# A change to a kernel

A Trainium2 kernel in raw Bass. Each change is traced through the code before it is run; then its result is given, and at the end why.

## The inputs

From the reference program:

~~~python
kernel_name = 'mk_gnn_ffn_d1_gnn_r32_81eb0f'
~~~

The reference program's inputs, by name, type and shape:

~~~text
x: float32 [3125, 256]
src: int32 [53125]
dst: int32 [53125]
edge_weight: float32 [53125]
L0_gnn_c1_w1: float32 [256, 256]
L0_gnn_c1_b1: float32 [256]
L0_gnn_c1_w2: float32 [256, 256]
L0_gnn_c1_b2: float32 [256]
L0_gnn_c1_g: float32 [256]
L0_gnn_c1_b: float32 [256]
L0_gnn_bn1_g: float32 [256]
L0_gnn_bn1_b: float32 [256]
L0_gnn_c2_w1: float32 [256, 256]
L0_gnn_c2_b1: float32 [256]
L0_gnn_c2_w2: float32 [256, 256]
L0_gnn_c2_b2: float32 [256]
L0_gnn_c2_g: float32 [256]
L0_gnn_c2_b: float32 [256]
L0_gnn_bn2_g: float32 [256]
L0_gnn_bn2_b: float32 [256]
L0_ffn_gate_w: float32 [256, 8]
L0_ffn_gate_b: float32 [8]
L0_ffn_w1: float32 [8, 256, 1024]
L0_ffn_b1: float32 [8, 1024]
L0_ffn_w2: float32 [8, 1024, 256]
L0_ffn_b2: float32 [8, 256]
~~~

## The kernel

This version passes the check below. Parts that the changes do not touch are left out, as marked.

~~~python
from contextlib import ExitStack
import numpy as np
import concourse.bass as bass
from concourse import mybir
F32 = mybir.dt.float32
F32R = mybir.dt.float32r
I32 = mybir.dt.int32
U32 = mybir.dt.uint32
ALU = mybir.AluOpType
ACT = mybir.ActivationFunctionType
AX_X = mybir.AxisListType.X
P = 128
EPS = 1e-5
FLT_MAX = float(np.finfo(np.float32).max)
NAN_TO_NUM_INF = 1e4
def gnn_moe_program(nc, x, src, dst, ew, conv, gate_w, gate_b, w1, b1, w2, b2, out):
    N, D = x.shape
    (E,) = src.shape
    NE, _, F = w1.shape
    H = D // P
    TILES = -(-N // P)
    TAIL = N - (TILES - 1) * P
    NPAD = TILES * P
    CHUNKS = -(-E // P)
    GROUPS = -(-CHUNKS // P)
    CROSS = TILES - 1
    BLOCK = 8
    GROUP = 4
    BODY = 2 * BLOCK
    ITER = CHUNKS // BODY
    BLOCKS = CHUNKS // BLOCK
    NGROUP = CHUNKS // GROUP
    XGROUP = CROSS // GROUP
    assert CROSS <= 24 and 96 + CHUNKS <= 512
    assert CHUNKS % BODY == 0 and CROSS % GROUP == 0 and H == 2
    NB = -(-N // 512)
    EARLY = [-(-(CHUNKS * 512 * (j + 1) // N + 8 + GROUP) // BODY) for j in range(NB)]
    EARLY = [i for i in EARLY if i <= ITER - 3]
    FT = F // P
    CAP = max(1, -(-5 * N // (4 * NE)))
    USED = CAP + CAP % 2
    ESLOT = 512
    ST = ESLOT // P
    ROW = 2 * D + 2
    FAR = 1 << 20
    assert CAP <= ESLOT and ST == 4 and NE % 2 == 0 and NE >= 6
    XG = [(0, 4), (4, 10), (10, 16), (16, 22), (22, TILES)]
    h_dram = [nc.dram_tensor(f"h{l}", (N, D), F32, kind="Internal").ap() for l in range(2)]
    ebuf = nc.dram_tensor("expert_rows", (NE * ESLOT, ROW), F32, kind="Internal").ap()
    with ExitStack() as ctx:
        def sb(name, shape, dt=F32):
            return ctx.enter_context(nc.sbuf_tensor(name, shape, dt))
        def sem(name):
            return ctx.enter_context(nc.semaphore(name))
        rows = sb("rows", [P, TILES, ROW])
        msgs = sb("msgs", [P, BODY, D])
        S = sb("S", [P, 2 * GROUP, P])
# ... lines 58 to 62 left out
        offs_f = sb("offs_f", [1, CHUNKS])
        offs = sb("offs", [1, CHUNKS], I32)
        late_f = sb("late_f", [1, NB + 1])
# ... lines 66 to 72 left out
        upper = sb("upper", [P, P])
        ones = sb("ones", [P, P])
# ... lines 75 to 79 left out
        gb = sb("gb", [P, NE])
# ... lines 81 to 86 left out
        sq = sb("sq", [P, TILES])
        rs = sb("rs", [P, TILES])
        warm = sb("warm", [P, 1])
        nmr = sb("nmr", [P, TILES])
        bst = sb("bst", [P, H, NB, 6])
# ... lines 92 to 95 left out
        bsc = sb("bsc", [P, H])
# ... lines 97 to 99 left out
        rank = sb("rank", [P, NE])
        base_i = sb("base_i", [P, NE], I32)
        base = sb("base", [P, NE])
        r1 = sb("r1", [P, TILES])
        r2 = sb("r2", [P, TILES])
        r3 = sb("r3", [P, TILES])
        r4 = sb("r4", [P, TILES])
        tok_i = sb("tok_i", [P, TILES], I32)
        tok_f = sb("tok_f", [P, TILES])
        slot_i = sb("slot_i", [P, TILES], I32)
        with ExitStack() as gnn:
            xnT = gnn.enter_context(nc.sbuf_tensor("xnT", [P, H, NPAD], F32))
            aggT = gnn.enter_context(nc.sbuf_tensor("aggT", [P, H, NPAD + P], F32))
            zT = gnn.enter_context(nc.sbuf_tensor("zT", [P, H, NPAD], F32))
# ... lines 114 to 118 left out
        GE = GROUPS * P
# ... lines 120 to 127 left out
        lg, ex, hot, tot, cum = (
            xnT[:, 1, NPAD - (k + 1) * TILES * NE:NPAD - k * TILES * NE].rearrange("p (t e) -> p t e", e=NE) for k in range(5))
        flat = rows[:, :, :].rearrange("p t r -> p (t r)")
        REST = ROW - D
# ... lines 132 to 138 left out
        bank = [ctx.enter_context(nc.psum_tensor(f"bank{i}", [P, 512], F32)) for i in range(8)]
# ... lines 140 to 144 left out
        consts = sem("consts")
# ... lines 146 to 149 left out
        dve_chain = sem("dve_chain")
# ... lines 151 to 163 left out
        tr_out = sem("tr_out")
# ... lines 165 to 184 left out
        act_in = sem("act_in")
        res_mul = sem("res_mul")
        pe_back = sem("pe_back")
        x1_ready = sem("x1_ready")
        pe_gate = sem("pe_gate")
        lg_ready = sem("lg_ready")
        exp_done = sem("exp_done")
        hot_ready = sem("hot_ready")
        pe_rank = sem("pe_rank")
        slots_ready = sem("slots_ready")
# ... lines 195 to 221 left out
        def expert_bias(i, k, f):
            return cols[:, bass.ds(i * (2 * FT) + (k * FT + f), 1)]
        B2, G, B, BNG, BNB = range(5)
        VEC = NE * FT
        def vec(l, which, h=None):
            c = VEC + (l * 5 + which) * H
            return cols[:, c:c + H] if h is None else cols[:, c + h:c + h + 1]
        PAIRS = [(2 * j, min(2, TILES - 2 * j)) for j in range(-(-TILES // 2))]
        NP = len(PAIRS)
        EDGES_AT = 3
        WIDTH = [min(512, N - 512 * j) for j in range(NB)]
        ZEROED = 2 * GROUP
        ACC = ZEROED + CHUNKS
        T_BANKS = ((6, 7), (5, 6, 7))
        H_BANKS = (4, 5, 0, 1)
        BACK_BANKS = (0, 1, 3, 4)
        STORES = len(XG) + 1
# ... lines 239 to 242 left out
        def experts(eng, one):
            one(0, 0, True, False)
            one(0, 1, False, False)
            with eng.Fori(1, NE // 2 - 1, 1) as i:
                for k in range(2):
                    one(i, k, False, False)
            one(NE // 2 - 1, 0, False, False)
            one(NE // 2 - 1, 1, False, True)
# ... lines 251 to 253 left out
            def load_x(g):
                a, b = XG[g]
                if b == TILES:
                    sp.wait_ge(tail_zero, 1)
                    sp.dma_start(rows[0:TAIL, TILES - 1, D:2 * D], x[(TILES - 1) * P:, :]).then_inc(x_in[g], 16)
                    b -= 1
                sp.dma_start(rows[:, a:b, D:2 * D], xt[:, a:b, :]).then_inc(x_in[g], 16)
# ... lines 261 to 317 left out
        def _(pool):
            nc.gpsimd.memset(metaI[:, 0, GROUPS - 1, :], 0).then_inc(meta_zero, 1)
            nc.gpsimd.memset(metaI[:, 1, GROUPS - 1, :], NPAD + P).then_inc(meta_zero, 1)
            nc.gpsimd.memset(metaF[:, 2, GROUPS - 1, :], 0.0).then_inc(meta_zero, 1)
            nc.gpsimd.memset(colsrc, 0.0).then_inc(meta_zero, 1)
            nc.gpsimd.iota(iota_i[:, :], [[1, P]], base=0, channel_multiplier=0).then_inc(consts, 1)
            nc.gpsimd.iota(bound_i[:, :], [[P, CROSS]], base=P, channel_multiplier=0).then_inc(consts, 1)
            nc.gpsimd.iota(rank_i[:, :], [[-1, NE]], base=NE, channel_multiplier=0).then_inc(consts, 1)
            nc.gpsimd.iota(base_i[:, :], [[ESLOT, NE]], base=0, channel_multiplier=0).then_inc(consts, 1)
            nc.gpsimd.iota(tok_i[:, :], [[P, TILES]], base=0, channel_multiplier=1).then_inc(consts, 1)
            nc.gpsimd.memset(ident[:, :], 0.0).then_inc(consts, 1)
            nc.gpsimd.memset(upper[:, :], 1.0).then_inc(consts, 1)
            nc.gpsimd.memset(ones[:, :], 1.0).then_inc(consts, 1)
            pool.wait_ge(consts, 8)
            nc.gpsimd.affine_select(out=ident[:, :], in_=ident[:, :], compare_op=ALU.not_equal, fill=1.0, base=0,
                                    pattern=[[-1, P]], channel_multiplier=1).then_inc(consts, 1)
# ... lines 334 to 384 left out
            pool.wait_ge(slots_ready, 1)
            for t in range(TILES):
                nc.gpsimd.indirect_dma_start(
# ... lines 388 to 410 left out
        def _(pe):
            pe.wait_ge(consts, 10)
            def rows_to_T(n, j):
                t, w = PAIRS[j]
                pe.wait_ge(rows_norm, n * TILES + t + w)
                B = T_BANKS[n]
                if j >= len(B):
                    pe.wait_ge(tr_out, n * NP + j + 1 - len(B))
                for h in range(H):
                    for k in range(w):
                        mm = nc.tensor.transpose(bank[B[j % len(B)]][:, h * 256 + k * P:h * 256 + (k + 1) * P],
                                                 rows[:, t + k, h * P:(h + 1) * P], ident[:, :])
                mm.then_inc(pe_tr, 1)
            def h_rows(l, j):
# ... lines 425 to 427 left out
                else:
                    pe.wait_ge(act_in, min(NB, -(-(t + w) * P // 512)) * H)
                if l == 0 and j == 2:
                    pe.wait_ge(metaE_done, 3)
                if j >= len(H_BANKS):
                    pe.wait_ge(h_sum, l * NP + j + 1 - len(H_BANKS))
                for k in range(w):
                    o = bank[H_BANKS[j % 4]][:, k * D:(k + 1) * D]
# ... lines 436 to 438 left out
            def z_blocks(first, end):
                for n in range(first * H, end * H):
                    j, fo = divmod(n, H)
                    if n >= 4:
                        pe.wait_ge(z_out, l * NB * H + n - 3)
                    for h in range(H):
                        mm = nc.tensor.matmul(bank[4 + n % 4][:, 0:WIDTH[j]], wc[:, l, 1, h, fo * P:(fo + 1) * P],
                                              aggT[:, h, 512 * j:512 * j + WIDTH[j]], start=(h == 0), stop=(h == H - 1))
                    mm.then_inc(pe_z, 1)
            def edges_to_partitions():
                pe.wait_ge(meta_rel, 1)
                for k in range(3):
                    for g in range(GROUPS):
                        a = relT[:, g, :] if k == 1 else metaF[:, k, g, :]
                        mm = nc.tensor.transpose(bank[k][:, g * P:(g + 1) * P], a, ident[:, :])
                mm.then_inc(p_ready, 1)
                for k in range(3):
                    for g in range(GROUPS):
                        a = farW[:, g, :] if k == 2 else metaF[:, k, g, :]
                        nc.tensor.matmul(bank[3][:, k * 32:k * 32 + CROSS], a, pick[:, g, :], start=(g == 0), stop=(g == GROUPS - 1))
                for g in range(GROUPS):
                    nc.tensor.matmul(bank[3][0:1, 24:25], nfar[:, g:g + 1], ones[:, 0:1], start=(g == 0), stop=(g == GROUPS - 1))
                for g in range(GROUPS):
                    mm = nc.tensor.matmul(bank[3][0:1, 96 + g * P:min(96 + (g + 1) * P, 512)], metaF[:, 1, g, 0:1],
                                          ident[:, 0:min(P, CHUNKS - g * P)], start=True, stop=True)
                mm.then_inc(pe_meta, 1)
# ... lines 465 to 479 left out
            for l in range(2):
# ... lines 481 to 516 left out
                z_blocks(len(EARLY), NB)
                pe.wait_ge(z_out, (l + 1) * NB * H)
            for j, (t, w) in enumerate(PAIRS):
                need = min(NB, -(-(t + w) * P // 512))
                pe.wait_ge(act_in, (NB + need) * H)
                if j >= 4:
                    pe.wait_ge(x1_ready, j - 3)
                for k in range(w):
                    for h in range(H):
                        mm = nc.tensor.transpose(bank[BACK_BANKS[j % 4]][:, k * D + h * P:k * D + (h + 1) * P],
                                                 zT[:, h, (t + k) * P:(t + k + 1) * P], ident[:, :])
                mm.then_inc(pe_back, 1)
            for j in range(NP + 2):
                if j < NP:
# ... lines 531 to 533 left out
                j -= 2
                t, w = PAIRS[j]
                pe.wait_ge(tr_out, NP + j + 1)
                for k in range(w):
                    o = bank[2][:, (t + k) * NE:(t + k + 1) * NE]
                    for h in range(H):
                        mm = nc.tensor.matmul(o, aggT[:, h, (t + k) * P:(t + k + 1) * P], gw[:, h, :], start=(h == 0), stop=(h == H - 1))
            mm.then_inc(pe_gate, 1)
            pe.wait_ge(hot_ready, 1)
            hots = hot[:, :, :].rearrange("p t e -> p (t e)")
            nc.tensor.matmul(bank[3][:, 0:TILES * NE], upper[:, :], hots, start=True, stop=True)
            nc.tensor.matmul(bank[4][:, 0:TILES * NE], ones[:, :], hots, start=True, stop=True).then_inc(pe_rank, 1)
            def expert_in(k, loads):
                pe.wait_ge(erow_in[k], loads)
                for h in range(H):
                    for s in range(ST):
                        mm = nc.tensor.transpose(bank[h][:, s * P:(s + 1) * P], erow[k][:, s, h * P:(h + 1) * P], ident[:, :])
                mm.then_inc(pe_in, 1)
# ... lines 552 to 584 left out
        def _(act):
            def layernorm_sqrt(n, g):
                a, b = XG[g]
                act.wait_ge(var_ready, n * len(XG) + g + 1)
                nc.scalar.activation(sq[:, a:b], sd[:, a:b], ACT.Sqrt).then_inc(sqrt_done, 1)
            def T_out(n, to, j):
                t, w = PAIRS[j]
                act.wait_ge(pe_tr, n * NP + j + 1)
                nc.scalar.copy(to[:, :, t * P:(t + w) * P],
                               bank[T_BANKS[n][j % len(T_BANKS[n])]][:, :].rearrange("p (h n) -> p h n", h=H)[:, :, 0:w * P]).then_inc(tr_out, 1)
            def h_rows_out(l, j):
                t, w = PAIRS[j]
                act.wait_ge(h_sum, l * NP + j + 1)
                nc.scalar.activation(rows[:, t:t + w, 0:D], rows[:, t:t + w, 0:D], ACT.Relu).then_inc(h_out, 1)
            def z_out_blocks(first, end):
                for n in range(first * H, end * H):
                    j, fo = divmod(n, H)
                    act.wait_ge(pe_z, l * NB * H + n + 1)
                    nc.scalar.activation(zT[:, fo, 512 * j:512 * j + WIDTH[j]], bank[4 + n % 4][:, 0:WIDTH[j]], ACT.Identity,
                                         bias=vec(l, B2, fo)).then_inc(z_out, 1)
            def norm_pairs(n, each):
                layernorm_sqrt(n, 0)
                for g, (a, b) in enumerate(XG):
                    act.wait_ge(norm_coef, n * len(XG) + g + 1)
                    for j in range(a // 2, -(-b // 2)):
                        if j == -(-b // 2) - 1:
                            if g + 1 < len(XG):
                                layernorm_sqrt(n, g + 1)
                            elif n:
                                nc.scalar.activation(warm[:, :], sq[:, 0:1], ACT.Exp)
                        for t in range(2 * j, min(2 * j + 2, b)):
                            nc.scalar.activation(rows[:, t, 0:D], rows[:, t, D:2 * D], ACT.Identity, bias=nmr[:, t:t + 1],
                                                 scale=rs[:, t:t + 1]).then_inc(rows_norm, 1)
                        each(j)
            def stage(b, c0):
                nc.scalar.copy(idx_now[:, b, :], metaE[:, 0, bass.ds(c0, BLOCK)])
                nc.scalar.copy(relw_now[:, b, :, :], metaE[:, 1:3, bass.ds(c0, BLOCK)]).then_inc(staged, 1)
# ... lines 622 to 646 left out
            for l in range(2):
# ... lines 648 to 654 left out
                for n, (a, b) in enumerate(zip([0] + ends, ends + [ITER - 1])):
                    with act.Fori(a, b, 1) as i:
                        for k in range(2):
                            act.wait_ge(acc_done, i * BODY + (l * ACC + ZEROED + (k + 1) * BLOCK))
                            stage(k, i * BODY + (k + 2) * BLOCK)
                    if n < len(EARLY):
                        with act.If(late == 0):
                            z_out_blocks(n, n + 1)
# ... lines 663 to 667 left out
                for k in range(2):
# ... lines 669 to 671 left out
                    for n in range(NB * H):
                        j, fo = divmod(n, H)
                        a = zT[:, fo, 512 * j:512 * j + WIDTH[j]]
                        if k == 0:
                            nc.scalar.activation(a, a, ACT.Relu, bias=bof[:, fo:fo + 1], scale=bsc[:, fo:fo + 1]).then_inc(y_out, 1)
                        elif l == 0:
                            nc.scalar.activation(a, a, ACT.Relu, bias=bof[:, fo:fo + 1], scale=bsc[:, fo:fo + 1]).then_inc(act_in, 1)
                        else:
                            act.wait_ge(res_mul, n + 1)
                            nc.scalar.activation(a, a, ACT.Relu, bias=bof[:, fo:fo + 1]).then_inc(act_in, 1)
            act.wait_ge(h_stored, 16 * STORES * 2)
            norm_pairs(1, lambda j: T_out(1, aggT, j - 2) if j >= 2 else None)
            for j in range(NP - 2, NP):
                T_out(1, aggT, j)
            act.wait_ge(lg_ready, 1)
            nc.scalar.activation(ex[:, :, :], lg[:, :, :], ACT.Exp).then_inc(exp_done, 1)
            act.wait_ge(slots_ready, 1)
# ... lines 689 to 692 left out
            def in_high(count):
                act.wait_ge(pe_in, count)
                for h in range(H):
                    nc.scalar.copy(inh[:, h, :], bank[h][:, 0:USED]).then_inc(inh_done, 1)
# ... lines 697 to 716 left out
        def _(dve):
            chain = [0]
            def then(ins):
                chain[0] += 1
                ins.then_inc(dve_chain, 1)
                dve.wait_ge(dve_chain, chain[0])
            def layernorm(n, g, arrived):
                a, b = XG[g]
                for t in range(a, b):
                    arrived(t)
                    c = nc.vector.bn_stats(st[:, t, :], rows[:, t, D:2 * D])
                then(c)
                for t in range(a, b):
                    c = nc.vector.bn_aggr(mv[:, t, :], st[:, t, :])
                then(c)
                nc.vector.tensor_scalar(sd[:, a:b], mv[:, a:b, 1], EPS, None, ALU.add).then_inc(var_ready, 1)
            def layernorm_coef(n, g):
                a, b = XG[g]
                dve.wait_ge(sqrt_done, n * len(XG) + g + 1)
                then(nc.vector.reciprocal(rs[:, a:b], sq[:, a:b]))
                nc.vector.scalar_tensor_tensor(out=nmr[:, a:b], in0=mv[:, a:b, 0], scalar=-1.0, in1=rs[:, a:b],
                                               op0=ALU.mult, op1=ALU.mult).then_inc(norm_coef, 1)
            def h_plus_bias(l, j):
                t, w = PAIRS[j]
                dve.wait_ge(pe_h, l * NP + j + 1)
                nc.vector.tensor_tensor(rows[:, t:t + w, 0:D], bank[H_BANKS[j % 4]][:, 0:w * D].rearrange("p (t d) -> p t d", t=w),
                                        b1row[:, l:l + 1, :].broadcast_to([P, w, D]), ALU.add).then_inc(h_sum, 1)
            nc.vector.memset(rows[:, TILES - 1, D:2 * D], 0.0).then_inc(tail_zero, 1)
            def edges_prepared():
# ... lines 746 to 751 left out
                then(nc.vector.tensor_copy(bound[:, :], bound_i[:, :]))
                dve.wait_ge(meta_f, 1)
# ... lines 754 to 765 left out
            def edges_placed():
                dve.wait_ge(pe_meta, 1)
                nc.vector.tensor_copy(idx_x[:, :], bank[3][:, 0:CROSS])
                nc.vector.tensor_tensor(metaX[:, 1, :], bank[3][:, 32:32 + CROSS], bound[:, :], ALU.subtract)
                nc.vector.tensor_copy(metaX[:, 2, :], bank[3][:, 64:64 + CROSS])
                nc.vector.tensor_copy(late_f[:, NB:], bank[3][0:1, 24:25])
                nc.vector.tensor_copy(offs[:, :], bank[3][0:1, 96:96 + CHUNKS])
                nc.vector.tensor_copy(offs_f[:, :], bank[3][0:1, 96:96 + CHUNKS]).then_inc(metaE_done, 1)
            def x_arrived(t):
                g = next(g for g, (a, b) in enumerate(XG) if a <= t < b)
                if XG[g][0] == t:
                    dve.wait_ge(x_in[g], 32 if XG[g][1] == TILES else 16)
# ... lines 778 to 794 left out
            for j, i in enumerate(EARLY):
                c = nc.vector.tensor_scalar(late_f[:, j:j + 1], offs_f[:, i * BODY - GROUP:i * BODY - GROUP + 1], 512.0 * (j + 1), None, ALU.is_lt)
            then(c)
            then(nc.vector.tensor_reduce(late_f[:, 0:1], late_f[:, :], AX_X, ALU.add))
            nc.vector.tensor_copy(late_i[:, :], late_f[:, 0:1]).then_inc(late_ready, 1)
            dve.wait_ge(late_ready, 1)
            late = dve.value_load(late_i[0:1, 0:1], min_val=0, max_val=E + NB)
            def build_S(half, q):
                b, c0 = (q // 2) % 2, (q % 2) * GROUP
                for k in range(GROUP):
                    c = nc.vector.tensor_scalar(S[:, half * GROUP + k, :], iota_f[:, :], relw_now[:, b, 0, c0 + k:c0 + k + 1],
                                                relw_now[:, b, 1, c0 + k:c0 + k + 1], ALU.is_equal, ALU.mult)
                c.then_inc(s_ready, 1)
            def stats(n):
                j, fo = divmod(n, H)
                return nc.vector.bn_stats(bst[:, fo, j, :], zT[:, fo, 512 * j:512 * j + WIDTH[j]])
            def z_stats(n):
                dve.wait_ge(z_out, l * NB * H + n + 1)
                return stats(n)
            for l in range(2):
# ... lines 815 to 822 left out
                for n, (a, b) in enumerate(zip([0] + ends, ends + [ITER])):
                    with dve.Fori(a, b, 1) as i:
                        for q in range(4):
# ... lines 826 to 833 left out
                            for k in range(GROUP):
                                dve.wait_ge(acc_done, i * BODY + (l * ACC + ZEROED + q * GROUP + k))
                                a = aggT[:, :, bass.ds(at[k], P)]
                                o = bank[2 * (q % 2) + k // 2][:, (k % 2) * 256:(k % 2 + 1) * 256].rearrange("p (h n) -> p h n", h=H)
                                nc.vector.tensor_tensor(a, a, o, ALU.add).then_inc(acc_done, 1)
                    if n < len(EARLY):
                        with dve.If(late == 0):
                            for k in range(n * H, (n + 1) * H):
                                z_stats(k)
# ... lines 843 to 860 left out
                for k in range(2):
# ... lines 862 to 875 left out
                    then(nc.vector.tensor_tensor(bms[:, :], bmv[:, :, 0], bsc[:, :], ALU.mult))
                    nc.vector.tensor_tensor(bof[:, :], vec(l, (B, BNB)[k]), bms[:, :], ALU.subtract).then_inc(coef_ready, 1)
            dve.wait_ge(coef_ready, 4)
            for n in range(NB * H):
                j, fo = divmod(n, H)
                a = zT[:, fo, 512 * j:512 * j + WIDTH[j]]
                nc.vector.scalar_tensor_tensor(out=a, in0=a, scalar=bsc[:, fo:fo + 1], in1=xnT[:, fo, 512 * j:512 * j + WIDTH[j]],
                                               op0=ALU.mult, op1=ALU.add).then_inc(res_mul, 1)
            done = 0
            for g, (a, b) in enumerate(XG):
# ... lines 886 to 890 left out
                done = -(-b // 2)
                layernorm(1, g, lambda t: dve.wait_ge(x1_ready, t // 2 + 1))
                if g:
                    layernorm_coef(1, g - 1)
            layernorm_coef(1, len(XG) - 1)
            dve.wait_ge(pe_gate, 1)
            L = bank[2][:, 0:TILES * NE].rearrange("p (t e) -> p t e", e=NE)
            def wide(a):
                return a[:, :].rearrange("p (t o) -> p t o", o=1).broadcast_to([P, TILES, NE])
            def each(a):
                return a[:, :].rearrange("p (o e) -> p o e", o=1).broadcast_to([P, TILES, NE])
            then(nc.vector.tensor_tensor(lg[:, :, :], L, each(gb), ALU.add))
            then(nc.vector.tensor_reduce(r1[:, :], lg[:, :, :], AX_X, ALU.max))
            nc.vector.tensor_tensor(lg[:, :, :], lg[:, :, :], wide(r1), ALU.subtract).then_inc(lg_ready, 1)
            dve.wait_ge(exp_done, 1)
            nc.vector.tensor_reduce(r1[:, :], ex[:, :, :], AX_X, ALU.max)
            then(nc.vector.tensor_reduce(r2[:, :], ex[:, :, :], AX_X, ALU.add))
            then(nc.vector.reciprocal(r3[:, :], r2[:, :]))
            nc.vector.tensor_tensor(rows[:, :, 2 * D + 1], r1[:, :], r3[:, :], ALU.mult)
            then(nc.vector.tensor_tensor(hot[:, :, :], ex[:, :, :], wide(r1), ALU.is_equal))
            then(nc.vector.tensor_tensor(hot[:, :, :], hot[:, :, :], each(rank), ALU.mult))
            then(nc.vector.tensor_reduce(r2[:, :], hot[:, :, :], AX_X, ALU.max))
            then(nc.vector.tensor_tensor(hot[:, :, :], hot[:, :, :], wide(r2), ALU.is_equal))
            then(nc.vector.tensor_scalar(r3[:, :], tok_f[:, :], float(N), None, ALU.is_lt))
            nc.vector.tensor_tensor(hot[:, :, :], hot[:, :, :], wide(r3), ALU.mult).then_inc(hot_ready, 1)
            dve.wait_ge(pe_rank, 1)
            then(nc.vector.tensor_copy(tot[:, :, :].rearrange("p t e -> p (t e)"), bank[4][:, 0:TILES * NE]))
            nc.vector.memset(cum[:, 0, :], 0.0)
            then(nc.vector.tensor_copy(cum[:, 1:, :], tot[:, :TILES - 1, :]))
            a, b, step = cum, tot, 1
            while step < TILES:
                nc.vector.tensor_copy(b[:, 0:step, :], a[:, 0:step, :])
                then(nc.vector.tensor_tensor(b[:, step:, :], a[:, step:, :], a[:, :TILES - step, :], ALU.add))
                a, b, step = b, a, 2 * step
            before = a
            then(nc.vector.tensor_tensor(cum[:, :, :], before[:, :, :], bank[3][:, 0:TILES * NE].rearrange("p (t e) -> p t e", e=NE), ALU.add))
            nc.vector.tensor_tensor(tot[:, :, :], hot[:, :, :], each(base), ALU.mult)
            then(nc.vector.tensor_tensor(cum[:, :, :], cum[:, :, :], hot[:, :, :], ALU.mult))
            nc.vector.tensor_reduce(r1[:, :], cum[:, :, :], AX_X, ALU.add)
            then(nc.vector.tensor_reduce(r2[:, :], tot[:, :, :], AX_X, ALU.add))
            nc.vector.tensor_scalar(r4[:, :], r1[:, :], float(CAP), float(FAR), ALU.is_gt, ALU.mult)
            then(nc.vector.scalar_tensor_tensor(out=r2[:, :], in0=r1[:, :], scalar=-1.0, in1=r2[:, :], op0=ALU.add, op1=ALU.add))
            nc.vector.tensor_scalar(r3[:, :], r3[:, :], -float(FAR), float(FAR), ALU.mult, ALU.add)
            then(nc.vector.tensor_tensor(r2[:, :], r2[:, :], r4[:, :], ALU.add))
            nc.vector.tensor_tensor(slot_i[:, :], r2[:, :], r3[:, :], ALU.add).then_inc(slots_ready, 1)
            for part in (hidh, hidl):
                for f in range(FT):
                    nc.vector.tensor_scalar(part[:, f, USED:], iota_f[:, 0:ESLOT - USED], 0.0, None, ALU.mult).then_inc(pads_done, 1)
            dve.wait_ge(w1h_done, 1)
            nc.vector.tensor_tensor(w1l[:, :, :], we1[:, :, :], w1h[:, :, :].bitcast(F32), ALU.subtract).then_inc(w1l_done, 1)
            dve.wait_ge(w2h_done, 1)
            nc.vector.tensor_tensor(w2l[:, :, :], we2[:, :, :], w2h[:, :, :].bitcast(F32), ALU.subtract).then_inc(w2l_done, 1)
            def in_low(count):
                for h in range(H):
                    dve.wait_ge(inh_done, count - H + h + 1)
                    nc.vector.tensor_tensor(inl[:, h, :], bank[h][:, 0:USED], inh[:, h, :].bitcast(F32), ALU.subtract).then_inc(inl_done, 1)
# ... lines 947 to 991 left out
_INS = ["x", "src", "dst", "edge_weight"] + [f"L0_gnn_{k}" for k in (
# ... lines 993 to 995 left out
def build(nc, ap, out):
    conv = []
    for l in (1, 2):
        c = {k: ap[f"L0_gnn_c{l}_{k}"] for k in ("w1", "b1", "w2", "b2", "g", "b")}
        c["bng"], c["bnb"] = ap[f"L0_gnn_bn{l}_g"], ap[f"L0_gnn_bn{l}_b"]
        conv.append(c)
    f = {k: ap[f"L0_ffn_{k}"] for k in ("gate_w", "gate_b", "w1", "b1", "w2", "b2")}
    gnn_moe_program(nc, ap["x"], ap["src"], ap["dst"], ap["edge_weight"], conv, f["gate_w"], f["gate_b"],
                    f["w1"], f["b1"], f["w2"], f["b2"], out)
def kernel(**inputs):
# ... lines 1006 to 1010 left out
    for name in _INS:
        a = _np.ascontiguousarray(inputs[name])
        arrays[f"in_{name}"] = a
        aps[name] = nc.dram_tensor(f"in_{name}", a.shape, mybir.dt.from_np(a.dtype), kind="ExternalInput").ap()
    out = nc.dram_tensor("out_x", arrays["in_x"].shape, F32, kind="ExternalOutput").ap()
# ... lines 1016 to 1019 left out
~~~

## The check

Each version is built for the chip and then run in the instruction-level simulator with its race detector on. The run must end, and the outputs must be finite and agree with the reference within bounds. A version can fail by a data race, a semaphore race, a deadlock, NaN or inf, wrong values, a read of memory that it has not written, or a refusal by the build. The simulator fills memory that was never written with NaN and refuses most reads of bytes that still belong to an earlier tile.

## Change 1, to the kernel above

~~~diff
--- before.py
+++ after.py
@@ -33,9 +33,18 @@
     XGROUP = CROSS // GROUP
     assert CROSS <= 24 and 96 + CHUNKS <= 512
     assert CHUNKS % BODY == 0 and CROSS % GROUP == 0 and H == 2
-    NB = -(-N // 512)
-    EARLY = [-(-(CHUNKS * 512 * (j + 1) // N + 8 + GROUP) // BODY) for j in range(NB)]
-    EARLY = [i for i in EARLY if i <= ITER - 3]
+    def chunks_by(node):
+        return -(-CHUNKS * node // N) + 8 + GROUP
+    START, EARLY = [0], []
+    while chunks_by(START[-1] + 512) <= (ITER - 2) * BODY:
+        START.append(START[-1] + 512)
+        EARLY.append(-(-chunks_by(START[-1]) // BODY))
+    more = ((ITER - 2) * BODY - 8 - GROUP - 1) * N // CHUNKS
+    if more > START[-1]:
+        START.append(more)
+        EARLY.append(ITER - 2)
+    START += list(range(START[-1] + 512, N, 512)) + [N]
+    NB = len(START) - 1
     FT = F // P
     CAP = max(1, -(-5 * N // (4 * NE)))
     USED = CAP + CAP % 2
@@ -86,7 +95,6 @@
         sd = sb("sd", [P, TILES])
         sq = sb("sq", [P, TILES])
         rs = sb("rs", [P, TILES])
-        warm = sb("warm", [P, 1])
         nmr = sb("nmr", [P, TILES])
         bst = sb("bst", [P, H, NB, 6])
         bmv = sb("bmv", [P, H, 2])
@@ -100,6 +108,11 @@
         rank = sb("rank", [P, NE])
         base_i = sb("base_i", [P, NE], I32)
         base = sb("base", [P, NE])
+        keep = sb("keep", [P, NE, 14])
+        invalid = sb("invalid", [P, TILES])
+        valid = sb("valid", [P, 1])
+        keep1 = sb("keep1", [P, NE, TILES - 14])
+        carry = sb("carry", [P, NE])
         r1 = sb("r1", [P, TILES])
         r2 = sb("r2", [P, TILES])
         r3 = sb("r3", [P, TILES])
@@ -125,8 +138,15 @@
             for k in range(2))
         farW = edges[:, 7 * GE:8 * GE].rearrange("p (g e) -> p g e", e=P)
         far = edges[:, 8 * GE:9 * GE].rearrange("p (g e) -> p g e", e=P)
-        lg, ex, hot, tot, cum = (
-            xnT[:, 1, NPAD - (k + 1) * TILES * NE:NPAD - k * TILES * NE].rearrange("p (t e) -> p t e", e=NE) for k in range(5))
+        PARTS = [(0, 14), (14, TILES)]
+        at = [0]
+        def tables(a, b):
+            t = []
+            for _ in range(6):
+                at[0] += NE * (b - a)
+                t.append(xnT[:, 1, NPAD - at[0]:NPAD - at[0] + NE * (b - a)].rearrange("p (e t) -> p e t", e=NE))
+            return t
+        gate_tables = [tables(a, b) for a, b in PARTS]
         flat = rows[:, :, :].rearrange("p t r -> p (t r)")
         REST = ROW - D
         erow, erest = ([flat[:, a + i * ST * w:a + (i + 1) * ST * w].rearrange("p (s r) -> p s r", s=ST) for i in range(2)]
@@ -136,6 +156,7 @@
         yo = msgs[:, 0:ST, :]
         hidf = msgs[:, ST:, :].rearrange("p j d -> p (j d)")[:, 0:4 * USED].rearrange("p (i s) -> p i s", i=4)
         fill = we1[:, 0, 0:ROW]
+        keeps = [k[:, :, :].rearrange("p e t -> p (e t)") for k in (keep, keep1)]
         bank = [ctx.enter_context(nc.psum_tensor(f"bank{i}", [P, 512], F32)) for i in range(8)]
         x_in = [sem(f"x_in{g}") for g in range(len(XG))]
         meta_zero = sem("meta_zero")
@@ -229,7 +250,9 @@
         PAIRS = [(2 * j, min(2, TILES - 2 * j)) for j in range(-(-TILES // 2))]
         NP = len(PAIRS)
         EDGES_AT = 3
-        WIDTH = [min(512, N - 512 * j) for j in range(NB)]
+        WIDTH = [b - a for a, b in zip(START, START[1:])]
+        def blocks_to(tile):
+            return sum(a < tile * P for a in START[:-1])
         ZEROED = 2 * GROUP
         ACC = ZEROED + CHUNKS
         T_BANKS = ((6, 7), (5, 6, 7))
@@ -323,7 +346,7 @@
             nc.gpsimd.iota(iota_i[:, :], [[1, P]], base=0, channel_multiplier=0).then_inc(consts, 1)
             nc.gpsimd.iota(bound_i[:, :], [[P, CROSS]], base=P, channel_multiplier=0).then_inc(consts, 1)
             nc.gpsimd.iota(rank_i[:, :], [[-1, NE]], base=NE, channel_multiplier=0).then_inc(consts, 1)
-            nc.gpsimd.iota(base_i[:, :], [[ESLOT, NE]], base=0, channel_multiplier=0).then_inc(consts, 1)
+            nc.gpsimd.iota(base_i[:, :], [[ESLOT, NE]], base=-1, channel_multiplier=0).then_inc(consts, 1)
             nc.gpsimd.iota(tok_i[:, :], [[P, TILES]], base=0, channel_multiplier=1).then_inc(consts, 1)
             nc.gpsimd.memset(ident[:, :], 0.0).then_inc(consts, 1)
             nc.gpsimd.memset(upper[:, :], 1.0).then_inc(consts, 1)
@@ -382,8 +405,10 @@
                         if u % GROUP == GROUP - 1:
                             pool.wait_ge(x_got, 16 * (l * CROSS + u + 1))
             pool.wait_ge(filled, 16 * NE * ST)
-            pool.wait_ge(slots_ready, 1)
             for t in range(TILES):
+                for p, (a, b) in enumerate(PARTS):
+                    if t == a:
+                        pool.wait_ge(slots_ready, p + 1)
                 nc.gpsimd.indirect_dma_start(
                     out=ebuf, out_offset=bass.IndirectOffsetOnAxis(ap=slot_i[:, t:t + 1], axis=0),
                     in_=rows[:, t, :], in_offset=None, bounds_check=NE * ESLOT - 1, oob_is_err=False,
@@ -426,7 +451,7 @@
                 if l == 0:
                     pe.wait_ge(tr_out, j + 1)
                 else:
-                    pe.wait_ge(act_in, min(NB, -(-(t + w) * P // 512)) * H)
+                    pe.wait_ge(act_in, blocks_to(t + w) * H)
                 if l == 0 and j == 2:
                     pe.wait_ge(metaE_done, 3)
                 if j >= len(H_BANKS):
@@ -443,7 +468,7 @@
                         pe.wait_ge(z_out, l * NB * H + n - 3)
                     for h in range(H):
                         mm = nc.tensor.matmul(bank[4 + n % 4][:, 0:WIDTH[j]], wc[:, l, 1, h, fo * P:(fo + 1) * P],
-                                              aggT[:, h, 512 * j:512 * j + WIDTH[j]], start=(h == 0), stop=(h == H - 1))
+                                              aggT[:, h, START[j]:START[j + 1]], start=(h == 0), stop=(h == H - 1))
                     mm.then_inc(pe_z, 1)
             def edges_to_partitions():
                 pe.wait_ge(meta_rel, 1)
@@ -517,8 +542,7 @@
                 z_blocks(len(EARLY), NB)
                 pe.wait_ge(z_out, (l + 1) * NB * H)
             for j, (t, w) in enumerate(PAIRS):
-                need = min(NB, -(-(t + w) * P // 512))
-                pe.wait_ge(act_in, (NB + need) * H)
+                pe.wait_ge(act_in, (NB + blocks_to(t + w)) * H)
                 if j >= 4:
                     pe.wait_ge(x1_ready, j - 3)
                 for k in range(w):
@@ -526,23 +550,31 @@
                         mm = nc.tensor.transpose(bank[BACK_BANKS[j % 4]][:, k * D + h * P:k * D + (h + 1) * P],
                                                  zT[:, h, (t + k) * P:(t + k + 1) * P], ident[:, :])
                 mm.then_inc(pe_back, 1)
+            def rank_part(p):
+                hots = gate_tables[p][2].rearrange("p e t -> p (e t)")
+                n = hots.shape[1]
+                pe.wait_ge(hot_ready, p + 1)
+                nc.tensor.matmul(bank[0][:, 0:n], upper[:, :], hots, start=True, stop=True)
+                nc.tensor.matmul(bank[1][:, 0:n], ones[:, :], hots, start=True, stop=True).then_inc(pe_rank, 1)
             for j in range(NP + 2):
                 if j < NP:
                     rows_to_T(1, j)
                 if j < 2:
                     continue
+                if j == NP:
+                    rank_part(0)
                 j -= 2
                 t, w = PAIRS[j]
                 pe.wait_ge(tr_out, NP + j + 1)
+                if t == PARTS[1][0]:
+                    pe.wait_ge(x1_ready, NP)
                 for k in range(w):
-                    o = bank[2][:, (t + k) * NE:(t + k + 1) * NE]
+                    o = bank[2 + (t >= PARTS[1][0])][:, (t + k) * NE:(t + k + 1) * NE]
                     for h in range(H):
                         mm = nc.tensor.matmul(o, aggT[:, h, (t + k) * P:(t + k + 1) * P], gw[:, h, :], start=(h == 0), stop=(h == H - 1))
-            mm.then_inc(pe_gate, 1)
-            pe.wait_ge(hot_ready, 1)
-            hots = hot[:, :, :].rearrange("p t e -> p (t e)")
-            nc.tensor.matmul(bank[3][:, 0:TILES * NE], upper[:, :], hots, start=True, stop=True)
-            nc.tensor.matmul(bank[4][:, 0:TILES * NE], ones[:, :], hots, start=True, stop=True).then_inc(pe_rank, 1)
+                if (t + w) in (PARTS[0][1], TILES):
+                    mm.then_inc(pe_gate, 1)
+            rank_part(1)
             def expert_in(k, loads):
                 pe.wait_ge(erow_in[k], loads)
                 for h in range(H):
@@ -600,7 +632,7 @@
                 for n in range(first * H, end * H):
                     j, fo = divmod(n, H)
                     act.wait_ge(pe_z, l * NB * H + n + 1)
-                    nc.scalar.activation(zT[:, fo, 512 * j:512 * j + WIDTH[j]], bank[4 + n % 4][:, 0:WIDTH[j]], ACT.Identity,
+                    nc.scalar.activation(zT[:, fo, START[j]:START[j + 1]], bank[4 + n % 4][:, 0:WIDTH[j]], ACT.Identity,
                                          bias=vec(l, B2, fo)).then_inc(z_out, 1)
             def norm_pairs(n, each):
                 layernorm_sqrt(n, 0)
@@ -610,8 +642,6 @@
                         if j == -(-b // 2) - 1:
                             if g + 1 < len(XG):
                                 layernorm_sqrt(n, g + 1)
-                            elif n:
-                                nc.scalar.activation(warm[:, :], sq[:, 0:1], ACT.Exp)
                         for t in range(2 * j, min(2 * j + 2, b)):
                             nc.scalar.activation(rows[:, t, 0:D], rows[:, t, D:2 * D], ACT.Identity, bias=nmr[:, t:t + 1],
                                                  scale=rs[:, t:t + 1]).then_inc(rows_norm, 1)
@@ -652,14 +682,13 @@
                 stage(0, 0)
                 stage(1, BLOCK)
                 ends = [e + 1 for e in EARLY]
-                for n, (a, b) in enumerate(zip([0] + ends, ends + [ITER - 1])):
+                for n, (a, b) in enumerate(zip([0] + ends, ends)):
                     with act.Fori(a, b, 1) as i:
                         for k in range(2):
                             act.wait_ge(acc_done, i * BODY + (l * ACC + ZEROED + (k + 1) * BLOCK))
                             stage(k, i * BODY + (k + 2) * BLOCK)
-                    if n < len(EARLY):
-                        with act.If(late == 0):
-                            z_out_blocks(n, n + 1)
+                    with act.If(late == 0):
+                        z_out_blocks(n, n + 1)
                 act.wait_ge(acc_done, l * ACC + ZEROED + (BLOCKS - 1) * BLOCK)
                 stage(0, CHUNKS)
                 with act.If(late > 0):
@@ -671,7 +700,7 @@
                     act.wait_ge(coef_ready, 2 * l + k + 1)
                     for n in range(NB * H):
                         j, fo = divmod(n, H)
-                        a = zT[:, fo, 512 * j:512 * j + WIDTH[j]]
+                        a = zT[:, fo, START[j]:START[j + 1]]
                         if k == 0:
                             nc.scalar.activation(a, a, ACT.Relu, bias=bof[:, fo:fo + 1], scale=bsc[:, fo:fo + 1]).then_inc(y_out, 1)
                         elif l == 0:
@@ -680,12 +709,19 @@
                             act.wait_ge(res_mul, n + 1)
                             nc.scalar.activation(a, a, ACT.Relu, bias=bof[:, fo:fo + 1]).then_inc(act_in, 1)
             act.wait_ge(h_stored, 16 * STORES * 2)
-            norm_pairs(1, lambda j: T_out(1, aggT, j - 2) if j >= 2 else None)
+            def exp_part(p):
+                act.wait_ge(lg_ready, p + 1)
+                nc.scalar.activation(gate_tables[p][1], gate_tables[p][0], ACT.Exp).then_inc(exp_done, 1)
+            def second_pair(j):
+                if j >= 2:
+                    T_out(1, aggT, j - 2)
+                if j == NP - 2:
+                    exp_part(0)
+            norm_pairs(1, second_pair)
             for j in range(NP - 2, NP):
                 T_out(1, aggT, j)
-            act.wait_ge(lg_ready, 1)
-            nc.scalar.activation(ex[:, :, :], lg[:, :, :], ACT.Exp).then_inc(exp_done, 1)
-            act.wait_ge(slots_ready, 1)
+            exp_part(1)
+            act.wait_ge(slots_ready, 2)
             act.wait_ge(w1_raw, 16)
             nc.scalar.copy(w1h[:, :, :], we1[:, :, :]).then_inc(w1h_done, 1)
             act.wait_ge(w2_raw, 16)
@@ -749,7 +785,13 @@
                 nc.vector.tensor_copy(base[:, :], base_i[:, :])
                 nc.vector.tensor_copy(tok_f[:, :], tok_i[:, :])
                 nc.vector.tensor_copy(rows[:, :, 2 * D].bitcast(I32), tok_i[:, :])
+                for k in (keep, keep1):
+                    nc.vector.memset(k[:, :, :], 1.0)
                 then(nc.vector.tensor_copy(bound[:, :], bound_i[:, :]))
+                for k in (keep, keep1):
+                    nc.vector.memset(k[:, :, 0], 0.0)
+                nc.vector.tensor_scalar(invalid[:, :], tok_f[:, :], float(N), float(FAR), ALU.is_ge, ALU.mult)
+                nc.vector.tensor_scalar(valid[:, :], tok_f[:, TILES - 1:], float(N), None, ALU.is_lt)
                 dve.wait_ge(meta_f, 1)
                 for g in range(GROUPS):
                     nc.vector.tensor_scalar(gt_first[:, g, :], bound[:, :], metaF[:, 1, g, 0:1], None, ALU.is_gt)
@@ -793,7 +835,7 @@
             dve.wait_ge(metaE_done, 4)
             nc.vector.memset(late_f[:, len(EARLY):NB], 0.0)
             for j, i in enumerate(EARLY):
-                c = nc.vector.tensor_scalar(late_f[:, j:j + 1], offs_f[:, i * BODY - GROUP:i * BODY - GROUP + 1], 512.0 * (j + 1), None, ALU.is_lt)
+                c = nc.vector.tensor_scalar(late_f[:, j:j + 1], offs_f[:, i * BODY - GROUP:i * BODY - GROUP + 1], float(START[j + 1]), None, ALU.is_lt)
             then(c)
             then(nc.vector.tensor_reduce(late_f[:, 0:1], late_f[:, :], AX_X, ALU.add))
             nc.vector.tensor_copy(late_i[:, :], late_f[:, 0:1]).then_inc(late_ready, 1)
@@ -807,7 +849,7 @@
                 c.then_inc(s_ready, 1)
             def stats(n):
                 j, fo = divmod(n, H)
-                return nc.vector.bn_stats(bst[:, fo, j, :], zT[:, fo, 512 * j:512 * j + WIDTH[j]])
+                return nc.vector.bn_stats(bst[:, fo, j, :], zT[:, fo, START[j]:START[j + 1]])
             def z_stats(n):
                 dve.wait_ge(z_out, l * NB * H + n + 1)
                 return stats(n)
@@ -820,7 +862,8 @@
                 dve.wait_ge(staged, l * (BLOCKS + 1) + 1)
                 build_S(0, 0)
                 ends = [e + 2 for e in EARLY]
-                for n, (a, b) in enumerate(zip([0] + ends, ends + [ITER])):
+                assert ends[-1] == ITER
+                for n, (a, b) in enumerate(zip([0] + ends, ends)):
                     with dve.Fori(a, b, 1) as i:
                         for q in range(4):
                             dve.wait_ge(p_ready, i * 4 + (l * NGROUP + q + 1))
@@ -836,10 +879,9 @@
                                 a = aggT[:, :, bass.ds(at[k], P)]
                                 o = bank[2 * (q % 2) + k // 2][:, (k % 2) * 256:(k % 2 + 1) * 256].rearrange("p (h n) -> p h n", h=H)
                                 nc.vector.tensor_tensor(a, a, o, ALU.add).then_inc(acc_done, 1)
-                    if n < len(EARLY):
-                        with dve.If(late == 0):
-                            for k in range(n * H, (n + 1) * H):
-                                z_stats(k)
+                    with dve.If(late == 0):
+                        for k in range(n * H, (n + 1) * H):
+                            z_stats(k)
                 with dve.If(late > 0):
                     dve.wait_ge(acc_done, (l + 1) * ACC)
                     for g in range(XGROUP):
@@ -878,8 +920,8 @@
             dve.wait_ge(coef_ready, 4)
             for n in range(NB * H):
                 j, fo = divmod(n, H)
-                a = zT[:, fo, 512 * j:512 * j + WIDTH[j]]
-                nc.vector.scalar_tensor_tensor(out=a, in0=a, scalar=bsc[:, fo:fo + 1], in1=xnT[:, fo, 512 * j:512 * j + WIDTH[j]],
+                a = zT[:, fo, START[j]:START[j + 1]]
+                nc.vector.scalar_tensor_tensor(out=a, in0=a, scalar=bsc[:, fo:fo + 1], in1=xnT[:, fo, START[j]:START[j + 1]],
                                                op0=ALU.mult, op1=ALU.add).then_inc(res_mul, 1)
             done = 0
             for g, (a, b) in enumerate(XG):
@@ -893,46 +935,63 @@
                 if g:
                     layernorm_coef(1, g - 1)
             layernorm_coef(1, len(XG) - 1)
-            dve.wait_ge(pe_gate, 1)
-            L = bank[2][:, 0:TILES * NE].rearrange("p (t e) -> p t e", e=NE)
-            def wide(a):
-                return a[:, :].rearrange("p (t o) -> p t o", o=1).broadcast_to([P, TILES, NE])
-            def each(a):
-                return a[:, :].rearrange("p (o e) -> p o e", o=1).broadcast_to([P, TILES, NE])
-            then(nc.vector.tensor_tensor(lg[:, :, :], L, each(gb), ALU.add))
-            then(nc.vector.tensor_reduce(r1[:, :], lg[:, :, :], AX_X, ALU.max))
-            nc.vector.tensor_tensor(lg[:, :, :], lg[:, :, :], wide(r1), ALU.subtract).then_inc(lg_ready, 1)
-            dve.wait_ge(exp_done, 1)
-            nc.vector.tensor_reduce(r1[:, :], ex[:, :, :], AX_X, ALU.max)
-            then(nc.vector.tensor_reduce(r2[:, :], ex[:, :, :], AX_X, ALU.add))
-            then(nc.vector.reciprocal(r3[:, :], r2[:, :]))
-            nc.vector.tensor_tensor(rows[:, :, 2 * D + 1], r1[:, :], r3[:, :], ALU.mult)
-            then(nc.vector.tensor_tensor(hot[:, :, :], ex[:, :, :], wide(r1), ALU.is_equal))
-            then(nc.vector.tensor_tensor(hot[:, :, :], hot[:, :, :], each(rank), ALU.mult))
-            then(nc.vector.tensor_reduce(r2[:, :], hot[:, :, :], AX_X, ALU.max))
-            then(nc.vector.tensor_tensor(hot[:, :, :], hot[:, :, :], wide(r2), ALU.is_equal))
-            then(nc.vector.tensor_scalar(r3[:, :], tok_f[:, :], float(N), None, ALU.is_lt))
-            nc.vector.tensor_tensor(hot[:, :, :], hot[:, :, :], wide(r3), ALU.mult).then_inc(hot_ready, 1)
-            dve.wait_ge(pe_rank, 1)
-            then(nc.vector.tensor_copy(tot[:, :, :].rearrange("p t e -> p (t e)"), bank[4][:, 0:TILES * NE]))
-            nc.vector.memset(cum[:, 0, :], 0.0)
-            then(nc.vector.tensor_copy(cum[:, 1:, :], tot[:, :TILES - 1, :]))
-            a, b, step = cum, tot, 1
-            while step < TILES:
-                nc.vector.tensor_copy(b[:, 0:step, :], a[:, 0:step, :])
-                then(nc.vector.tensor_tensor(b[:, step:, :], a[:, step:, :], a[:, :TILES - step, :], ALU.add))
-                a, b, step = b, a, 2 * step
-            before = a
-            then(nc.vector.tensor_tensor(cum[:, :, :], before[:, :, :], bank[3][:, 0:TILES * NE].rearrange("p (t e) -> p t e", e=NE), ALU.add))
-            nc.vector.tensor_tensor(tot[:, :, :], hot[:, :, :], each(base), ALU.mult)
-            then(nc.vector.tensor_tensor(cum[:, :, :], cum[:, :, :], hot[:, :, :], ALU.mult))
-            nc.vector.tensor_reduce(r1[:, :], cum[:, :, :], AX_X, ALU.add)
-            then(nc.vector.tensor_reduce(r2[:, :], tot[:, :, :], AX_X, ALU.add))
-            nc.vector.tensor_scalar(r4[:, :], r1[:, :], float(CAP), float(FAR), ALU.is_gt, ALU.mult)
-            then(nc.vector.scalar_tensor_tensor(out=r2[:, :], in0=r1[:, :], scalar=-1.0, in1=r2[:, :], op0=ALU.add, op1=ALU.add))
-            nc.vector.tensor_scalar(r3[:, :], r3[:, :], -float(FAR), float(FAR), ALU.mult, ALU.add)
-            then(nc.vector.tensor_tensor(r2[:, :], r2[:, :], r4[:, :], ALU.add))
-            nc.vector.tensor_tensor(slot_i[:, :], r2[:, :], r3[:, :], ALU.add).then_inc(slots_ready, 1)
+            def wide(v, a, b):
+                return v[:, a:b].rearrange("p (o t) -> p o t", o=1).broadcast_to([P, NE, b - a])
+            def each(v, n):
+                return v[:, :].rearrange("p (e o) -> p e o", o=1).broadcast_to([P, NE, n])
+            def by_token(table):
+                return table.rearrange("p e t -> p t e")
+            def choose(p):
+                a, b = PARTS[p]
+                n = b - a
+                lg, ex, hot, hb, _, _ = gate_tables[p]
+                logits = bank[2 + p][:, a * NE:b * NE].rearrange("p (t e) -> p e t", e=NE)
+                dve.wait_ge(pe_gate, p + 1)
+                then(nc.vector.tensor_tensor(lg, logits, each(gb, n), ALU.add))
+                then(nc.vector.tensor_reduce(r1[:, a:b], by_token(lg), AX_X, ALU.max))
+                nc.vector.tensor_tensor(lg, lg, wide(r1, a, b), ALU.subtract).then_inc(lg_ready, 1)
+                dve.wait_ge(exp_done, p + 1)
+                nc.vector.tensor_reduce(r2[:, a:b], by_token(ex), AX_X, ALU.add)
+                then(nc.vector.tensor_reduce(r1[:, a:b], by_token(ex), AX_X, ALU.max))
+                nc.vector.reciprocal(r3[:, a:b], r2[:, a:b])
+                then(nc.vector.tensor_tensor(hot, ex, wide(r1, a, b), ALU.is_equal))
+                nc.vector.tensor_tensor(rows[:, a:b, 2 * D + 1], r1[:, a:b], r3[:, a:b], ALU.mult)
+                then(nc.vector.tensor_tensor(hot, hot, each(rank, n), ALU.mult))
+                then(nc.vector.tensor_reduce(r4[:, a:b], by_token(hot), AX_X, ALU.max))
+                c = nc.vector.tensor_tensor(hot, hot, wide(r4, a, b), ALU.is_equal)
+                if b == TILES:
+                    then(c)
+                    c = nc.vector.tensor_scalar(hot[:, :, n - 1], hot[:, :, n - 1], valid[:, 0:1], None, ALU.mult)
+                c.then_inc(hot_ready, 1)
+                dve.wait_ge(hot_ready, p + 1)
+                then(nc.vector.tensor_tensor(hb, hot, each(base, n), ALU.mult))
+                then(nc.vector.tensor_reduce(r2[:, a:b], by_token(hb), AX_X, ALU.add))
+                nc.vector.tensor_tensor(r2[:, a:b], r2[:, a:b], invalid[:, a:b], ALU.add)
+            def slots(p):
+                a, b = PARTS[p]
+                n = b - a
+                _, _, hot, _, upto, cum = gate_tables[p]
+                in_tile, whole = (bank[k][:, 0:NE * n].rearrange("p (e t) -> p e t", e=NE) for k in range(2))
+                flat2 = upto.rearrange("p e t -> p (e t)")
+                dve.wait_ge(pe_rank, p + 1)
+                nc.vector.tensor_copy(cum, in_tile)
+                then(nc.vector.tensor_tensor_scan(flat2, keeps[p], bank[1][:, 0:NE * n], 0.0, ALU.mult, ALU.add))
+                c = nc.vector.tensor_tensor(cum, cum, upto, ALU.add)
+                if p == 0:
+                    nc.vector.tensor_copy(carry[:, :], upto[:, :, n - 1])
+                else:
+                    then(c)
+                    c = nc.vector.tensor_tensor(cum, cum, each(carry, n), ALU.add)
+                then(c)
+                then(nc.vector.tensor_tensor(cum, cum, whole, ALU.subtract))
+                then(nc.vector.tensor_tensor(cum, cum, hot, ALU.mult))
+                then(nc.vector.tensor_reduce(r1[:, a:b], by_token(cum), AX_X, ALU.add))
+                nc.vector.tensor_scalar(r4[:, a:b], r1[:, a:b], float(CAP), float(FAR), ALU.is_gt, ALU.mult)
+                then(nc.vector.tensor_tensor(r2[:, a:b], r2[:, a:b], r1[:, a:b], ALU.add))
+                nc.vector.tensor_tensor(slot_i[:, a:b], r2[:, a:b], r4[:, a:b], ALU.add).then_inc(slots_ready, 1)
+            for p in range(2):
+                choose(p)
+                slots(p)
             for part in (hidh, hidl):
                 for f in range(FT):
                     nc.vector.tensor_scalar(part[:, f, USED:], iota_f[:, 0:ESLOT - USED], 0.0, None, ALU.mult).then_inc(pads_done, 1)
~~~

### Trace

1. The hunks, in order.
- `START`, `EARLY`, `NB`: node blocks get unequal edges, and the last early block ends at iteration `ITER - 2`.
- `warm` is removed. `keep`, `keep1`, `invalid`, `valid` and `carry` are added.
- The gate tables become six per part, expert-major, at the end of `xnT[:, 1]`.
- `WIDTH` and `blocks_to` change. `base_i` starts at -1. Pool waits on `slots_ready` once per part.
- PE: `z_blocks` slices; `act_in` counts; `rank_part` on banks 0 and 1; gate logits on banks 2 and 3; two `pe_gate` increments.
- ACT: slices; the empty last loop segment is dropped; `exp_part`; `slots_ready` 2.
- DVE: constants; the late test; slices; `choose` and `slots`.

2. Sizes. `XG` ends `(22, TILES)`, with `CROSS <= 24` and `CROSS % GROUP == 0`, so TILES = 25, NP = 13, NPAD = 3200 and N is 3073 to 3200. `CAP <= ESLOT` and the gate columns leave NE from 8 to 20; NE = 8 is used for examples. `min(96 + (g + 1) * P, 512)` suggests CHUNKS is 400 or 416.

3. Block edges with N = 3200 and CHUNKS = 400: ITER = 25 and the limit is 23*16 = 368. `chunks_by` gives 76, 140, 204, 268 and 332 at 512 to 2560, and 396 at 3072, which stops the loop. `EARLY` is 5, 9, 13, 17, 21. `more` = (368-13)*3200//400 = 2840, above 2560, so 23 is appended. `START` ends 2560, 2840, 3200; NB = 7. Widths stay within one bank at 512 or less. `late_f[:, 6:7]` is one column, so the memset is not empty. `ends[-1] == ITER` holds: 23+2 = 25. Some other CHUNKS (256, say) would repeat an entry; 416 gives 22 and 24, with no repeat.

4. Does the dropped last segment lose work? ACT ran `ends + [ITER - 1]`; now its last end is 24 = ITER-1. DVE's last end is 25. Both old final segments would have been empty. Trips covered are 0..23 on ACT and 0..24 on DVE. ACT's last `stage` starts at 23*16+24 = 392, the last block. Coverage is complete.

5. Could ACT's `z_out_blocks(5, 6)`, now before `stage(0, CHUNKS)`, hold everything up? It waits for `pe_z`. `z_blocks` for n = 10 waits for `z_out` n-3 = 7, reached by ACT after block 3's segment. PE's own edge loop is left out, so where its early block sits cannot be read. Edge data through chunk 399 is already staged at that point. No printed wait forms a cycle.

6. Is the late test right for block 5? It reads `offs_f` at 23*16-4 = 364 against 2840. If that chunk starts below 2840, `late` is raised and the other path runs. Otherwise, with sorted chunks, windows from chunk 364 on start at or after 2840, clear of the columns that the early block reads. That matches the earlier blocks' rule.

7. `blocks_to(tile)` counts block starts below tile*128. Tile 23 ends at 2944, beyond 2840, giving 7 blocks; tile 22 ends at 2816, giving 6. `act_in` rises H per block in the order j, fo, so the count covers exactly the needed columns.

8. Gate tables. Six tables take 6*8*14 = 672 and 6*8*11 = 528 columns, so `xnT[:, 1, 2000:3200]`. Who still reads `xnT`? The residual loop on DVE reads it under `res_mul`; `act_in`, `pe_back` and `x1_ready` follow before `choose(0)`. The `at = [0]` cell is used by `tables` at once; DVE's `at[k]` is bound in lines left out.

9. Does `exp_part(0)` deadlock? ACT reaches it at j = 11, after norms of pairs 0..11 and `T_out` 0..9. `layernorm_sqrt(1, 4)` was issued at j = 10, and pair 11 already waited for `norm_coef` 10, so DVE is past `layernorm_coef(1, 4)`. `lg_ready` 1 needs `pe_gate` 1: pair 6, t+w = 14, at PE trip 8. That trip needs norms through pair 8 and `tr_out` NP+7, all given by then. PE then needs pair 12's norm at trip 12, which follows `exp_part(0)`. `rank_part(0)` at trip 13 needs only `hot_ready` 1. After it, pairs 11 and 12 need ACT's last two `T_out`, which precede `exp_part(1)`. No cycle.

10. PSUM. Bank 3 serves `BACK_BANKS`; `pe.wait_ge(x1_ready, NP)` at t = 14 precedes its first gate write and, in PE order, the writes to banks 0 and 1. DVE reads bank 2 only after `pe_gate` 1, and later gates go to bank 3. `rank_part(1)` overwrites banks 0 and 1 after `hot_ready` 2, which DVE raises after `slots(0)` chained its last read, `tensor_tensor(cum, cum, whole, ...)`. Transposes use banks 5, 6 and 7. Each gate group finishes its two matmuls before another `start` in its bank, so the bit clearing that the Trainium skill's PSUM page describes does no harm.

11. Scan. `keeps[p]` is SBUF and `bank[1]` is PSUM: one PSUM tensor input, which the same page permits on VectorE. With keep 0 at each expert's first tile, state = keep*state + total restarts per expert. Lengths match: 112 and 88. Both memsets of `keep` are separated by the `then` on `bound`.

12. Ranks. `in_tile + upto - whole` is the in-tile inclusive count plus earlier tiles; part 1 adds `carry`, the last inclusive total of part 0. `base` is e*512-1, so rank 1 gives slot e*512. Padded tokens have hot zeroed by `valid`, r1 = 0, and `invalid` adds 1048576: out of range and dropped. Over-capacity ranks get the same from `r4`.

13. Is the chain sound where `then(c)` names the add while the `carry` copy was issued after it? The add completes before the subtract. `carry` is next read in `slots(1)`, after many later waits on the same FIFO queue. `r2`'s unchained add with `invalid` is also followed by chained waits before `r2` is read. `r3` is covered by the wait on `hot`. The VectorE page warns that queue order does not protect a read after write; each such pair here has a wait at or after the writer.

14. Scatter. Pool starts t < 14 after `slots_ready` 1. Those `rows` were normalised before `T_out`, the gate and `choose(0)`; column 2D+1 is written in `choose(0)`. DVE's writes to `rows` and `slot_i` in `choose(1)` and `slots(1)` touch tiles 14..24 only. ACT's later norms touch tile 24.

15. Removed waits: ACT's `slots_ready` 1 becomes 2, so `w1h` waits for both parts. `hidh` pads follow `slots(1)`, hence `pe_rank` 2. Any SP wait on these counters sits in lines left out. `warm` had no reader and only primed Exp. Space grows by about 1 KiB.

16. Weighing. No fault followed from a printed line. The riskiest access is `rank_part` reusing banks 0 and 1, closed by `pe.wait_ge(hot_ready, p + 1)` with the chained read of `whole`. The remaining doubt is the unseen PE edge loop with the later `EARLY` and unseen waits on semaphores that now count to 2. A pass is forecast.

Verdict before the run: it passes the check (chance of passing: 79 in 100).

### Result

The version passed the check.

## Why change 1 passed

A near version failed with a data race:

~~~text
PsumBankConflict: PSUM bank conflict (core 0): DVE READ(bank2) and the earlier PE WRITE(bank2) both use PSUM bank 2, partitions 0-31, and nothing orders them: the earlier instruction is PE instruction #2030 and engine DVE is only synchronized with PE instructions through #2017.
Prior Instruction I-2775 :  PE Matmult wait:S[tr_out]>=22 out=[dt.float32@bank2_set+128:[[512, 128], [1, 8]]] in=[dt.float32@gw_set:[[16, 128], [1, 8]], dt.float32@aggT_set+2048:[[6656, 128], [1, 128]]] start_tensor_calc=True stop_tensor_calc=False tile_size=(128, 128) tile_position=(0, 0) 
[cut]
~~~

From that version to this one (the hunks that bear on the fault; 2 others are left out):

~~~diff
--- before.py
+++ after.py
@@ -567,6 +567,8 @@
                 t, w = PAIRS[j]
                 pe.wait_ge(tr_out, NP + j + 1)
+                if t == PARTS[1][0]:
+                    pe.wait_ge(x1_ready, NP)
                 for k in range(w):
-                    o = bank[2][:, (t + k) * NE:(t + k + 1) * NE]
+                    o = bank[2 + (t >= PARTS[1][0])][:, (t + k) * NE:(t + k + 1) * NE]
                     for h in range(H):
                         mm = nc.tensor.matmul(o, aggT[:, h, (t + k) * P:(t + k + 1) * P], gw[:, h, :], start=(h == 0), stop=(h == H - 1))
@@ -944,5 +946,5 @@
                 n = b - a
                 lg, ex, hot, hb, _, _ = gate_tables[p]
-                logits = bank[2][:, a * NE:b * NE].rearrange("p (t e) -> p e t", e=NE)
+                logits = bank[2 + p][:, a * NE:b * NE].rearrange("p (t e) -> p e t", e=NE)
                 dve.wait_ge(pe_gate, p + 1)
                 then(nc.vector.tensor_tensor(lg, logits, each(gb, n), ALU.add))
~~~

The gate logits are the riskiest access. After the matmul that raises `pe_gate` to 1, PE goes on to the second part's first gate matmuls without waiting for `choose(0)`, while that same signal releases DVE to read the first part's logits there. The deciding rule is that two engines may not use one PSUM bank on the same partitions unless something orders them. The message reports it and the Trainium skill's PSUM page states it, adding that a different address in the bank still collides.

In this version `bank[2 + (t >= PARTS[1][0])]` and `logits = bank[2 + p]` keep PE's gate matmuls out of bank 2 from tile 14 on. Bank 3 is also in `BACK_BANKS`; `pe.wait_ge(x1_ready, NP)` holds PE until all 13 pairs are counted. The increments of `x1_ready` are in left-out lines.

The near version kept every logit in bank 2. The named write waits for `tr_out` 22 = 13 + 8 + 1, which is pair 8. Its output offset 128 is tile 16 times 8 experts, so it belongs to the second part. The DVE read is likely the first add in `choose(0)`; the message does not name it. Columns are disjoint, yet the bank is shared. The original kernel was protected because its single `pe_gate` increment followed every gate matmul.

On a chip. No chip run of this version is shown, and a pass in the simulator leaves that open.

The trace in hindsight. Step 10 decided it: "DVE reads bank 2 only after `pe_gate` 1, and later gates go to bank 3". Step 9's deadlock check also holds on recount. Step 16 called `rank_part` the riskiest access and the near version failed at the gate logits. The near version's message confirms what the trace fixed by inference: NP = 13, and NE = 8, which step 2 used only as an example. Step 5 rested on PE's left-out edge loop, step 15 on unseen SP waits, and the exact CHUNKS value on a hint; the pass settles the first two for the simulator only.

To carry over. When a stage is split so that one engine consumes the first part while TensorE produces the second, check that the parts sit in different PSUM banks, and that the new bank's earlier readers are waited for; disjoint columns are not enough.
